# A change to a kernel

A Trainium2 kernel in raw Bass. Each change is traced through the code before it is run; then its result is given, and at the end why.

## The inputs

From the reference program:

~~~python
kernel_name = 'mk_gnn_preln_d1_gnn_r32_fc3a4d'
_drawn_inputs = setup_inputs
def setup_inputs(seed: int=0):
    np.random.seed(seed)
    _w = jnp.asarray
    def _rec_inputs():
        import jax
        import jax.numpy as jnp
        _gk = jax.random.key(seed)
        x = -0.0003713 + 1 * jax.random.normal(jax.random.fold_in(_gk, 1), (50000, 256), jnp.float32)
        src = jax.random.randint(jax.random.fold_in(_gk, 2), (25000,), 0, 50000, jnp.int32)
        dst = jax.random.randint(jax.random.fold_in(_gk, 3), (25000,), 0, 50000, jnp.int32)
        _o = jnp.argsort(dst, stable=True)
        src = src[_o]
        dst = dst[_o]
        edge_attr_64 = 0.000189758 + 1.00013 * jax.random.normal(jax.random.fold_in(_gk, 11), (25000, 64), jnp.float32)
        return (x, src, dst, edge_attr_64)
    x, src, dst, edge_attr_64 = _rec_inputs()
    def _L0_gnn_setup():
        import jax, jax.numpy as jnp
        import numpy as np
        N_NODES = 50000
        N_EDGES = 25000
        NODE_DIM = 256
        EDGE_DIM = 64
        HIDDEN = 512
        OUT_DIM = 256
        key = jax.random.key(seed)
        ks = jax.random.split(key, 6)
        node_features = jax.random.normal(ks[0], (N_NODES, NODE_DIM), dtype=jnp.float32)
        edge_index = jax.random.randint(ks[1], (2, N_EDGES), 0, N_NODES, dtype=jnp.int64)
        edge_features = jax.random.normal(ks[2], (N_EDGES, EDGE_DIM), dtype=jnp.float32)
        in_dim = EDGE_DIM + NODE_DIM
        W1 = jax.random.normal(ks[3], (in_dim, HIDDEN), dtype=jnp.float32) * (1.0 / np.sqrt(in_dim))
        b1 = jnp.zeros((HIDDEN,), dtype=jnp.float32)
        W2 = jax.random.normal(ks[4], (HIDDEN, OUT_DIM), dtype=jnp.float32) * (1.0 / np.sqrt(HIDDEN))
        b2 = jnp.zeros((OUT_DIM,), dtype=jnp.float32)
        return {'node_features': node_features, 'edge_index': edge_index, 'edge_features': edge_features, 'W1': W1, 'b1': b1, 'W2': W2, 'b2': b2}
    _L0_gnn_all = _L0_gnn_setup()
    _L0_gnn_in = {k: v for k, v in _L0_gnn_all.items() if k in ('W1', 'b1', 'W2', 'b2')}
    del _L0_gnn_all
    return {'x': x, 'src': src, 'dst': dst, 'edge_attr_64': edge_attr_64, 'L0_gnn_W1': _L0_gnn_in['W1'], 'L0_gnn_b1': _L0_gnn_in['b1'], 'L0_gnn_W2': _L0_gnn_in['W2'], 'L0_gnn_b2': _L0_gnn_in['b2']}
def setup_inputs(seed=0):
    import zlib
    import numpy as np
    out = dict(_drawn_inputs(seed))
    spreads = {'L0_gnn_b1': (0.0, 0.1), 'L0_gnn_b2': (0.0, 0.1)}
    factors = {}
    for name, (base, spread) in spreads.items():
        noise = np.random.default_rng([zlib.crc32(name.encode()), seed]).standard_normal(out[name].shape)
        drawn = base * np.exp(spread * noise) if base else spread * noise
        out[name] = jnp.asarray(drawn.astype(out[name].dtype))
    for name, factor in factors.items():
        out[name] = (out[name] * factor).astype(out[name].dtype)
    return out
~~~

## The kernel

This version passes the check below. Parts that the changes do not touch are left out, as marked.

~~~python
from contextlib import ExitStack
import concourse.bass as bass
from concourse import mybir
ALU = mybir.AluOpType
ACT = mybir.ActivationFunctionType
AX_X = mybir.AxisListType.X
F32 = mybir.dt.float32
F32R = mybir.dt.float32r
BF16 = mybir.dt.bfloat16
I32 = mybir.dt.int32
U32 = mybir.dt.uint32
P = 128
SUB = 4
TILE = SUB * P
EPS = 1e-5
def past(eng, sem, value):
    if not isinstance(value, int) or value > 0:
        eng.wait_ge(sem, value)
def build(nc, x, src, dst, edge_attr, w1, b1, w2, b2, out):
    N, D = x.shape
    E, DE = edge_attr.shape
    H = w1.shape[1]
    CD, CH = D // P, H // P
    assert w1.shape[0] == DE + D and w2.shape == (H, D) and 2 * DE == P and CD == 2 and CH == 4
    QP = 32
    QN = P // QP
    QF = D // QN
    MOVED = 16 * QN
    assert QF == CD * QP
    TILES = -(-N // TILE)
# ... lines 31 to 34 left out
    EP, GR = 125, 20
    ER_ = E // EP
    GP = ER_ // GR
    assert EP * GP * GR == E
    KS = SUB + 1
    CAP = E - P
    HALO = P
    EVEN = EP // 16 * 16
    WIDE = ER_ + 2 * HALO
# ... lines 44 to 47 left out
    with ExitStack() as ctx:
        def sb(name, shape, dt=F32):
            return ctx.enter_context(nc.sbuf_tensor(name, shape, dt))
        def ps(name, shape, dt=F32):
            return ctx.enter_context(nc.psum_tensor(name, shape, dt))
        def sem(name):
            return ctx.enter_context(nc.semaphore(name))
# ... lines 55 to 57 left out
        base = sb("base", [P, TILES, SUB])
        half = sb("half", [P, SUB])
        eps = sb("eps", [P, SUB])
        ones_bf = sb("ones_bf", [P, 1], BF16)
        ones_f = sb("ones_f", [P, 1])
# ... lines 63 to 92 stand in the diff
        X = [sb(f"X{b}", [P, SUB, D]) for b in range(2)]
        XB = [sb(f"XB{b}", [P, SUB, D]) for b in range(2)]
        O = [sb(f"O{b}", [P, SUB, D]) for b in range(2)]
        HN = [sb(f"HN{b}", [P, SUB, D]) for b in range(2)]
        HQ = [sb(f"HQ{b}", [P, SUB * QN, QF]) for b in range(2)]
        stats = [sb(f"stats{b}", [P, SUB, 6]) for b in range(2)]
        mv = [sb(f"mv{b}", [P, SUB, 2]) for b in range(2)]
        veps = [sb(f"veps{b}", [P, SUB]) for b in range(2)]
        negm = [sb(f"negm{b}", [P, SUB]) for b in range(2)]
        rstd = [sb(f"rstd{b}", [P, SUB]) for b in range(2)]
# ... lines 103 to 108 stand in the diff
        OH = [sb(f"OH{b}", [P, SUB, P], F32R) for b in range(2)]
        HT = sb("HT", [P, CD, TILE])
        HT_hi = [sb(f"HT_hi{b}", [P, CD, TILE], F32R) for b in range(2)]
        HT_lo = [sb(f"HT_lo{b}", [P, CD, TILE], F32R) for b in range(2)]
# ... lines 113 to 133 left out
        g_means_dram = nc.dram_tensor("g_means_dram", (N, DE), F32).ap()
        g_tab_dram = nc.dram_tensor("g_tab_dram", (N, 2), F32).ap()
        table_dram = nc.dram_tensor("table_dram", (E, 2), F32).ap()
        PA = ps("PA", [P, TILE])
        PS = ps("PS", [P, 2, 256])
        P1 = [ps(f"P1{i}", [P, TILE]) for i in range(4)]
        P2 = [ps(f"P2{i}", [P, 2 * D]) for i in range(2)]
        def bank(m):
            return P1[(m + 2) % CH]
        def out_bank(j):
            return (P2 + P1)[j]
        def nodes(t):
# ... lines 146 to 151 stand in the diff
        s_w = [sem(f"s_w{i}") for i in range(4)]
        s_b2 = sem("s_b2")
        s_dst = sem("s_dst")
        s_wide = sem("s_wide")
        s_dstw = sem("s_dstw")
# ... lines 157 to 175 stand in the diff
        s_rest = sem("s_rest")
        s_win = [sem(f"s_win{b}") for b in range(2)]
        s_xb = sem("s_xb")
        s_stats = sem("s_stats")
        s_mv = sem("s_mv")
        s_pool = sem("s_pool")
# ... lines 182 to 187 stand in the diff
        s_oh = sem("s_oh")
        s_sum = sem("s_sum")
        s_hq = [sem(f"s_hq{b}") for b in range(2)]
        s_th = sem("s_th")
        s_hhi = sem("s_hhi")
# ... lines 193 to 222 left out
        def into_quadrants(eng, b):
            for q in range(QN):
                eng.dma_start(HQ[b][q * QP:(q + 1) * QP, :, :],
                              HN[b][:, :, q * QF:(q + 1) * QF]).then_inc(s_hq[b], 16)
# ... lines 227 to 234 stand in the diff
                if isinstance(t, int) and t == TILES - 1:
                    sp.dma_start(X[b][0:PART, FULL, :], x[N - PART:N, :]).then_inc(s_rest, 16)
                    sp.wait_ge(s_rest, 16)
                    sp.dma_start(X[b][:, 0:FULL, :],
# ... lines 239 to 245 stand in the diff
                                                                     max_val=most)
                return values
            def load_windows(t, b):
                if isinstance(t, int):
                    past(sp, s_es, t - 1)
                    past(sp, s_rel, t - 1)
                where = start_i[0:1, t * KS:t * KS + SUB] if isinstance(t, int) else start_i[0:1, bass.ds(t * KS, SUB)]
                with sp.If(flag[0] == 0):
                    s = starts(where, CAP)
                    for k in range(SUB):
                        sp.dma_start(ER[b][:, k, :], edge_attr[bass.ds(s[k], P), :]).then_inc(s_win[b], 16)
                        sp.dma_start(DT[b][:, k, :], table_dram[bass.ds(s[k], P), :]).then_inc(s_win[b], 16)
                with sp.Else():
                    s = starts(where, N - P)
                    for k in range(SUB):
# ... lines 261 to 266 stand in the diff
                if isinstance(t, int) and t == TILES - 1:
                    sp.wait_ge(s_fin, SUB * t + FULL)
# ... lines 269 to 271 left out
                    sp.dma_start(out[N - PART:N, :], O[b][0:PART, FULL, :]).then_inc(s_out[b], 16)
                else:
# ... lines 274 to 302 stand in the diff
            sp.wait_ge(s_wide, 2)
            for first, n in ((0, EVEN), (EVEN, EP - 1 - EVEN)):
                after = bass.AP(dst.tensor, dst.offset + (first + 1) * ER_, [[ER_, n], [1, HALO]])
                sp.dma_start(dst_w[first:first + n, HALO + ER_:WIDE], after).then_inc(s_dstw, 16)
            for first, n in ((1, EVEN), (1 + EVEN, EP - 1 - EVEN)):
                ahead_of = bass.AP(dst.tensor, dst.offset + first * ER_ - HALO, [[ER_, n], [1, HALO]])
                sp.dma_start(dst_w[first:first + n, 0:HALO], ahead_of).then_inc(s_dstw, 16)
            sp.wait_ge(s_x[0], 16)
# ... lines 311 to 331 stand in the diff
            move(3, 1)
            store(1, 1)
            with sp.Fori(1, TILES // 2 - 2) as i:
                for h in range(2):
                    load_x(2 * i + (h + 3), (h + 3) % 2)
                    load_windows(2 * i + (h + 3), (h + 3) % 2)
# ... lines 338 to 346 left out
            sp.wait_ge(s_out[0], 16 * (TILES // 2))
            sp.wait_ge(s_out[1], 16 * (TILES // 2 + 1))
        @block.gpsimd
        def _(pool):
            def norm(t, b):
                pool.wait_ge(s_mv, SUB * t + SUB)
                past(pool, s_ln, SUB * (t - 1))
                pool.tensor_tensor(veps[b][:], mv[b][:, :, 1], eps[:], ALU.add).then_inc(s_pool, 1)
                pool.tensor_scalar(negm[b][:], mv[b][:, :, 0], -1.0, None, ALU.mult).then_inc(s_pool, 1)
                pool.wait_ge(s_pool, 3 * t + 2)
                pool.tensor_tensor(rstd[b][:], veps[b][:], half[:], ALU.pow).then_inc(s_pool, 1)
                pool.wait_ge(s_pool, 3 * t + 3)
# ... lines 359 to 366 stand in the diff
                pool.tensor_tensor(E_both[b][:, :, 1, :], ES[b][:], E_both[b][:, :, 0, :], ALU.subtract).then_inc(s_elo, 1)
# ... lines 368 to 374 stand in the diff
            pool.memset(ones_bf[:], 1.0).then_inc(s_const, 1)
            pool.memset(ones_f[:], 1.0).then_inc(s_const, 1)
# ... lines 377 to 409 stand in the diff
            with pool.If(flag != 0):
                zero = below[:, 0:GP // 2, :].rearrange("p a b -> p (a b)").bitcast(F32)
                width = zero.shape[1]
                pool.wait_ge(s_found, 1)
# ... lines 414 to 416 left out
                total = (N + EP) * (DE + 1)
                per = total // EP
                assert per * EP == total
                rows = flat.rearrange("(p r) -> p r", p=EP)
                pieces = [(a, min(a + width, per)) for a in range(0, per, width)]
                for a, z in pieces:
                    pool.dma_start(rows[:, a:z], zero[:, 0:z - a]).then_inc(s_gclear, 16)
# ... lines 424 to 431 left out
                with pool.Fori(0, SLOTS) as i:
# ... lines 433 to 436 left out
                    pool.indirect_dma_start(g_old[:], None, g_sums_dram[:, :],
                                            bass.IndirectOffsetOnAxis(ap=g_dst[:].bitcast(U32), axis=0)).then_inc(s_gold, 16)
# ... lines 439 to 444 left out
                with pool.Fori(0, BLOCKS) as i:
                    pool.dma_start(g_blk[:], g_sums_dram[bass.ds(i * (EP * NQ), EP * NQ), :]
                                   .rearrange("(p q) d -> p q d", p=EP)).then_inc(s_gn, 16)
                    pool.wait_ge(s_gnv, 3 * i + 3)
# ... lines 449 to 459 stand in the diff
            pool.tensor_tensor(w2_both[:, :, 1, :], w2_raw[:], w2_both[:, :, 0, :], ALU.subtract).then_inc(s_wlo, 1)
            norm(2, 0)
# ... lines 462 to 467 stand in the diff
            pool.wait_ge(s_oh, 3 * SUB)
            residual_in(2, 0)
# ... lines 470 to 481 left out
        def _(act):
            act.dma_start(X[0][:], x[0:TILE, :].rearrange("(j p) d -> p j d", p=P)).then_inc(s_x[0], 16)
            for q in range(QN):
                act.dma_start(w1_raw[q * QP:(q + 1) * QP, :, :],
                              w1[DE + q * QF:DE + (q + 1) * QF, :].rearrange("(c f) h -> f c h", f=QP)).then_inc(s_w[0], 16)
            act.dma_start(b2_row[:], b2.rearrange("(o d) -> o d", o=1).to_broadcast([P, D])).then_inc(s_b2, 16)
            def layernorm(t, b, js=range(SUB)):
# ... lines 489 to 495 stand in the diff
                    act.activation(into, rows, ACT.Relu, bias=shift[b][:, j:j + 1],
                                   scale=rstd[b][:, j:j + 1]).then_inc(s_ln, 1)
            def edges_high(t, b):
                act.wait_ge(s_es, t + 1)
                past(act, s_sum, t - 1)
                act.activation(E_both[b][:, :, 0, :], ES[b][:], ACT.Copy).then_inc(s_ehi, 1)
            def transposed_high(t, b):
                past(act, s_l1, CH * (t - 1))
                for c in range(CD):
                    act.wait_ge(s_th, 2 * t + c + 1)
                    act.activation(HT_hi[b][:, c, :], turned(t, c), ACT.Copy).then_inc(s_hhi, 1)
            def means_high(t):
                past(act, s_l1, CH * t)
                act.wait_ge(s_sum, t + 1)
                act.activation(QB[0:DE, :], PA[0:DE, :], ACT.Copy).then_inc(s_qhi, 1)
                act.wait_ge(s_qhi, 2 * t + 1)
                act.activation(QA[0:DE, :], QB[0:DE, :], ACT.Copy).then_inc(s_qhi, 1)
            def hidden_high(t):
                for m in range(CH):
                    act.wait_ge(s_l1, CH * t + m + 1)
# ... lines 516 to 538 stand in the diff
            means_high(1)
            edges_high(2, 0)
            hidden_high(1)
            transposed_high(2, 0)
            means_high(2)
# ... lines 544 to 555 left out
            hidden_high(TILES - 1)
        @block.vector
        def _(dve):
            def stat(t, b, js):
                if js[0] == 0:
# ... lines 561 to 571 stand in the diff
                if not isinstance(t, int):
                    ends(t, b)
                for j in range(SUB):
                    dve.bn_aggr(mv[b][:, j, :], stats[b][:, j, :]).then_inc(s_mv, 1)
            dve.memset(dst_w[0:1, 0:HALO], -1).then_inc(s_wide, 1)
            dve.memset(dst_w[96:EP, HALO + ER_:WIDE], 1 << 20).then_inc(s_wide, 1)
            dve.memset(QB[DE:P, :].bitcast(F32), 1.0).then_inc(s_ones, 1)
            dve.wait_ge(s_dst, 32)
            dve.tensor_copy(lasts[:], dst_w[:, HALO:HALO + ER_].rearrange("p (g r) -> p g r", r=GR)[:, :, GR - 1]).then_inc(s_srch, 1)
            dve.wait_ge(s_srch, 1)
            dve.wait_ge(s_const, 1)
# ... lines 583 to 610 stand in the diff
                    dve.wait_ge(s_hq[b], moved(t, b))
                dve.transpose(HT[:, c, :].rearrange("p (j n k) -> p k j n", j=SUB, k=QN),
                              HQ[b][:, :, c * QP:(c + 1) * QP].rearrange("p (k j) f -> p k j f", k=QN)).then_inc(s_th, 1)
            def transposed_low(t, b):
                for c in range(CD):
                    dve.wait_ge(s_hhi, 2 * t + c + 1)
                    if c == 0:
                        past(dve, s_l1, CH * (t - 1))
                    dve.tensor_tensor(HT_lo[b][:, c, :], turned(t, c), HT_hi[b][:, c, :], ALU.subtract).then_inc(s_hlo, 1)
            def means_low(t):
                dve.wait_ge(s_qhi, 2 * t + 1)
                dve.tensor_tensor(QA[DE:P, :], PA[0:DE, :], QB[0:DE, :], ALU.subtract).then_inc(s_qpart, 1)
                dve.wait_ge(s_qpart, t + 1)
                dve.tensor_tensor(QA[DE:P, 0:P], PA[DE:P, 0:P], QA[DE:P, 0:P], ALU.add).then_inc(s_qlo, 1)
# ... lines 625 to 629 left out
            def residual(t, b, j):
                dve.wait_ge(s_l2, SUB * t + j + 1)
                if j == 0:
                    dve.wait_ge(s_xb, t + 1)
                    past(dve, s_out[b], 16 * (t // 2) if isinstance(t, int) else 8 * t - 8 * b)
                some = slice(0, min(P, nodes(t).stop - j * P))
                dve.tensor_tensor(XB[b][some, j, :], out_bank(j)[some, D:2 * D], XB[b][some, j, :],
                                  ALU.add).then_inc(s_half, 1)
                dve.wait_ge(s_half, SUB * t + j + 1)
                dve.tensor_tensor(O[b][some, j, :], out_bank(j)[some, 0:D], XB[b][some, j, :], ALU.add).then_inc(s_fin, 1)
            def step(t, b, later=True, latest=True):
# ... lines 641 to 660 left out
                for j in groups(t)[1:]:
                    residual(t, b, j)
            dve.wait_ge(s_const, 6)
            dve.wait_ge(s_alike, 1)
            dve.tensor_tensor_scan(ahead[:, 0:HALO + ER_], alike[:, 0:HALO + ER_], alike[:, 0:HALO + ER_], 0.0,
                                   ALU.mult, ALU.add).then_inc(s_runs, 1)
# ... lines 667 to 683 stand in the diff
                    dve.wait_ge(s_gin, 32 * i + 32)
                    dve.tensor_copy(g_dstf[:], g_dst[:]).then_inc(s_gv, 1)
                    dve.wait_ge(s_gv, 9 * i + 1)
                    dve.tensor_scalar(g_row[:], iota_row[0:EP, 0:EP], 0.0, g_dstf[:], ALU.mult, ALU.add).then_inc(s_gv, 1)
                    dve.wait_ge(s_gp, 2 * i + 1)
                    dve.tensor_scalar(g_same[:], PA[0:EP, 0:EP], g_dstf[:], None, ALU.is_equal).then_inc(s_gv, 1)
                    dve.tensor_scalar(g_earlier[:], iota_row[0:EP, 0:EP], part_id[0:EP, :], None, ALU.is_lt).then_inc(s_gv, 1)
                    dve.wait_ge(s_gv, 9 * i + 4)
                    dve.tensor_tensor(g_earlier[:], g_earlier[:], g_same[:], ALU.mult).then_inc(s_gv, 1)
                    dve.wait_ge(s_gv, 9 * i + 5)
                    dve.tensor_reduce(g_count[:], g_earlier[:], AX_X, ALU.max).then_inc(s_gv, 1)
                    dve.scalar_tensor_tensor(out=g_move[:], in0=part_id[0:EP, :], scalar=float(N), in1=g_dstf[:],
                                             op0=ALU.add, op1=ALU.subtract).then_inc(s_gv, 1)
                    dve.wait_ge(s_gv, 9 * i + 7)
                    dve.scalar_tensor_tensor(out=g_idx[:], in0=g_move[:], scalar=g_count[:], in1=g_dstf[:],
                                             op0=ALU.mult, op1=ALU.add).then_inc(s_gv, 1)
                    dve.wait_ge(s_gold, 16 * i + 16)
                    dve.wait_ge(s_gp, 2 * i + 2)
                    dve.tensor_tensor(g_new[:], g_old[:], PS[0:EP, 0, 0:DE + 1], ALU.add).then_inc(s_gv, 1)
                with dve.Fori(0, BLOCKS) as i:
                    dve.wait_ge(s_gn, 16 * i + 16)
                    dve.tensor_scalar(g_cnt[:], g_blk[:, :, DE:DE + 1], 1.0, None, ALU.max).then_inc(s_gnv, 1)
                    dve.wait_ge(s_gnv, 3 * i + 1)
                    dve.reciprocal(g_rcp[:], g_cnt[:]).then_inc(s_gnv, 1)
# ... lines 708 to 713 stand in the diff
                for j in range(SUB):
# ... lines 715 to 727 stand in the diff
            onehot(1, 1)
            means_low(1)
            for j in range(SUB):
                residual(0, 0, j)
            ends(2, 0)
# ... lines 733 to 736 left out
            aggregate(3, 1)
            hidden_low(1, CH - 1)
            transpose(2, 0, 0)
            transpose(2, 0, 1)
            transposed_low(2, 0)
# ... lines 742 to 749 stand in the diff
                    step(2 * i + h, h)
            step(TILES - 2, 0, latest=False)
            step(TILES - 1, 1, later=False, latest=False)
        @block.tensor
        def _(pe):
            found = PS[:].rearrange("p a b -> p (a b)")
            pe.wait_ge(s_const, 3)
            for g in range(GP):
                pe.wait_ge(s_below, g + 1)
# ... lines 759 to 766 stand in the diff
                past(pe, s_qhi, 2 * t)
                past(pe, s_qlo, t)
                pe.matmul(PA[:, 0:P], E_both[b][:, 0, :, :].rearrange("p a d -> p (a d)"), OH[b][:, 0, :],
                          start=True, stop=True)
                for k in groups(t)[1:]:
                    cols = slice(k * P, (k + 1) * P)
                    pe.matmul(PA[0:DE, cols], E_both[b][:, k, 0, :], OH[b][:, k, :], start=(k == 1), stop=False)
                    last = pe.matmul(PA[0:DE, cols], E_both[b][:, k, 1, :], OH[b][:, k, :], start=False,
                                     stop=(k == groups(t)[-1]))
                last.then_inc(s_sum, 1)
            def layer1_nodes(t, b, m):
# ... lines 778 to 781 left out
                cols = slice(m * P, (m + 1) * P)
# ... lines 783 to 786 left out
            def layer1_means(t, m):
# ... lines 788 to 790 left out
                cols = slice(m * P, (m + 1) * P)
                pe.matmul(bank(m)[:, nodes(t)], wa_hi[:, cols], QA[:, nodes(t)], start=False, stop=False)
                pe.matmul(bank(m)[:, nodes(t)], wb_lo[:, cols], QB[:, nodes(t)], start=False, stop=True).then_inc(s_l1, 1)
            def layer2(t):
                for j, ms in ((0, (0, 1, 2)), (1, (0, 1, 2)), (0, (3,)), (1, (3,)), (2, (0, 1, 2, 3)), (3, (0, 1, 2, 3))):
                    if j not in groups(t):
                        continue
                    rows = slice(j * P, min((j + 1) * P, nodes(t).stop))
# ... lines 799 to 810 left out
            def step(t, b, later=True):
                for m in range(CH):
# ... lines 813 to 815 left out
                    if m == 1 and later and not (isinstance(t, int) and t < 2):
                        edge_means(t + 1, 1 - b)
                if isinstance(t, int) and t == 0:
# ... lines 819 to 826 stand in the diff
                    pe.wait_ge(s_ln, SUB * t + j + 1)
                    for c in range(CD):
                        last = pe.transpose(P2[c][:, j * P:(j + 1) * P], HN[t][:, j, c * P:(c + 1) * P], ident[:])
# ... lines 830 to 858 stand in the diff
                for h in range(2):
                    step(2 * i + h, h)
            step(TILES - 2, 0)
            step(TILES - 1, 1, later=False)
# ... lines 863 to 879 left out
~~~

## The check

Each version is built for the chip and then run in the instruction-level simulator with its race detector on. The run must end, and the outputs must be finite and agree with the reference within bounds. A version can fail by a data race, a semaphore race, a deadlock, NaN or inf, wrong values, a read of memory that it has not written, or a refusal by the build. The simulator fills memory that was never written with NaN and refuses most reads of bytes that still belong to an earlier tile. The race detector takes semaphore waits and drains, with what follows from them, as order. Queue order serves between TensorE's matmuls and transposes, except in the row-tile case below; on another engine it does not order a compute instruction's write after an earlier compute instruction's read, whatever the distance. It also counts as data races, when nothing orders them, two engines on one PSUM bank and 32-partition quadrant, reads included; two matmuls from different row tiles of one tiling mode into one bank and quadrant; and two Pool instructions in which different Q7 cores both read or both write the same 16 partitions, the cores being counted from each operand's start partition. A wait on an engine's compute instruction covers its earlier compute instructions. Most reads of SBUF or PSUM bytes last written under another tensor's name are refused, padding included.

## Change 1, to the kernel above

~~~diff
--- before.py
+++ after.py
@@ -63,30 +63,28 @@
         b2_row = sb("b2_row", [P, D])
         w1_raw = sb("w1_raw", [P, CD, H])
         wa_raw = sb("wa_raw", [P, H])
-        b1_raw = sb("b1_raw", [P, H])
+        ab_raw = sb("ab_raw", [P, H])
         w2_raw = sb("w2_raw", [P, CH, D])
         w1_hi = sb("w1_hi", [P, CD, H], F32R)
         w1_lo = sb("w1_lo", [P, CD, H], F32R)
         wa_hi = sb("wa_hi", [P, H], F32R)
         wb_lo = sb("wb_lo", [P, H], F32R)
-        b1_hi = sb("b1_hi", [P, H], F32R)
+        ab_hi = sb("ab_hi", [P, H], F32R)
         w2_both = sb("w2_both", [P, CH, 2, D], F32R)
         dst_w = sb("dst_w", [EP, WIDE], I32)
+        dst_f = sb("dst_f", [EP, WIDE])
         alike = sb("alike", [EP, WIDE])
         ahead = sb("ahead", [EP, WIDE])
         behind = sb("behind", [EP, WIDE])
-        total = sb("total", [EP, ER_])
         table = sb("table", [EP, ER_, 2])
         lasts = sb("lasts", [EP, GP])
         thresholds = sb("thresholds", [EP, TILES, KS])
         below = sb("below", [EP, GP, KS * TILES], BF16)
-        dst_f = sb("dst_f", [EP, WIDE])
         rise = sb("rise", [EP, WIDE - 1])
         least = sb("least", [EP, 1])
         fall = sb("fall", [EP, 1])
-        start_f = sb("start_f", [1, KS * TILES])
         start_i = sb("start_i", [1, KS * TILES], I32)
-        end_f = sb("end_f", [1, TILES, SUB])
+        rank_f = sb("rank_f", [1, KS * TILES])
         reach = sb("reach", [1, TILES, SUB])
         longest = sb("longest", [1, 1])
         flag_i = sb("flag_i", [1, 1], I32)
@@ -103,6 +101,7 @@
         shift = [sb(f"shift{b}", [P, SUB]) for b in range(2)]
         ER = [sb(f"ER{b}", [P, SUB, DE]) for b in range(2)]
         DT = [sb(f"DT{b}", [P, SUB, 2]) for b in range(2)]
+        share = [sb(f"share{b}", [P, SUB]) for b in range(2)]
         rel = [sb(f"rel{b}", [P, SUB]) for b in range(2)]
         ES = [sb(f"ES{b}", [P, SUB, DE]) for b in range(2)]
         E_both = [sb(f"E_both{b}", [P, SUB, 2, DE], F32R) for b in range(2)]
@@ -146,6 +145,10 @@
             return slice(0, LAST if isinstance(t, int) and t == TILES - 1 else TILE)
         def groups(t):
             return range(GROUPS if isinstance(t, int) and t == TILES - 1 else SUB)
+        def rows_of(t, b):
+            if isinstance(t, int) and t == 2:
+                return HQ[1][:].rearrange("p (j q) f -> p j (q f)", j=SUB)
+            return X[b][:]
         def turned(t, c):
             return P2[c][:] if isinstance(t, int) and t < 2 else HT[:, c, :]
         s_const = sem("s_const")
@@ -157,19 +160,21 @@
         s_alike = sem("s_alike")
         s_rise = sem("s_rise")
         s_ones = sem("s_ones")
+        s_turned = sem("s_turned")
         s_target = sem("s_target")
         s_runs = sem("s_runs")
         s_table = sem("s_table")
         s_tabled = sem("s_tabled")
+        s_again = sem("s_again")
         s_whi = sem("s_whi")
         s_wlo = sem("s_wlo")
         s_wblo = sem("s_wblo")
         s_below = sem("s_below")
         s_fall = sem("s_fall")
         s_fallen = sem("s_fallen")
+        s_ranks = sem("s_ranks")
         s_found = sem("s_found")
         s_srch = sem("s_srch")
-        s_first = sem("s_first")
         s_starti = sem("s_starti")
         s_start = sem("s_start")
         s_x = [sem(f"s_x{b}") for b in range(2)]
@@ -182,6 +187,7 @@
         s_norm = sem("s_norm")
         s_ln = sem("s_ln")
         s_rel = sem("s_rel")
+        s_share = sem("s_share")
         s_ehi = sem("s_ehi")
         s_es = sem("s_es")
         s_elo = sem("s_elo")
@@ -227,8 +233,9 @@
         @block.sync
         def _(sp):
             def load_x(t, b):
-                past(sp, s_ln, SUB * (t - 1))
-                past(sp, s_xb, t - 1)
+                if not (isinstance(t, int) and t == 2):
+                    past(sp, s_ln, SUB * (t - 1))
+                    past(sp, s_xb, t - 1)
                 if not isinstance(t, int):
                     past(sp, s_es, t - 1)
                     past(sp, s_rel, t - 1)
@@ -239,7 +246,7 @@
                                  x[t * TILE:N - PART, :].rearrange("(j p) d -> p j d", p=P)).then_inc(s_x[b], 16)
                 else:
                     rows = x[t * TILE:(t + 1) * TILE, :] if isinstance(t, int) else x[bass.ds(t * TILE, TILE), :]
-                    sp.dma_start(X[b][:], rows.rearrange("(j p) d -> p j d", p=P)).then_inc(s_x[b], 16)
+                    sp.dma_start(rows_of(t, b), rows.rearrange("(j p) d -> p j d", p=P)).then_inc(s_x[b], 16)
             flag = []
             def starts(where, most):
                 _, values = nc.values_load_multi_w_load_instructions(where, engines=[mybir.EngineType.SP], min_val=0,
@@ -261,6 +268,8 @@
                         sp.dma_start(ER[b][:, k, :], g_means_dram[bass.ds(s[k], P), :]).then_inc(s_win[b], 16)
                         sp.dma_start(DT[b][:, k, :], g_tab_dram[bass.ds(s[k], P), :]).then_inc(s_win[b], 16)
             def move(t, b):
+                if isinstance(t, int) and t == 3:
+                    sp.wait_ge(s_xb, 3)
                 sp.wait_ge(s_ln, SUB * t + SUB)
                 into_quadrants(sp, b)
             def store(t, b):
@@ -274,29 +283,30 @@
                     sp.wait_ge(s_fin, SUB * t + SUB)
                     rows = out[t * TILE:(t + 1) * TILE, :] if isinstance(t, int) else out[bass.ds(t * TILE, TILE), :]
                     sp.dma_start(rows.rearrange("(j p) d -> p j d", p=P), O[b][:]).then_inc(s_out[b], 16)
-            def search_windows(b):
-                with sp.If(flag[0] == 0):
-                    s = starts(start_i[0:1, 0:SUB], CAP)
-                    for k in range(SUB):
-                        sp.dma_start(ER[b][:, k, :], edge_attr[bass.ds(s[k], P), :]).then_inc(s_win[b], 16)
-                    sp.wait_ge(s_target, 2)
-                    sp.wait_ge(s_table, 1)
-                    into = table_dram.rearrange("(p r) o -> p r o", p=EP)
-                    for rows in (slice(0, EVEN), slice(EVEN, EP)):
-                        sp.dma_start(into[rows, :, :], table[rows, :, :]).then_inc(s_tabled, 16)
-                    load_x(2, 0)
-                    sp.wait_ge(s_tabled, 32)
-                    for k in range(SUB):
-                        sp.dma_start(DT[b][:, k, :], table_dram[bass.ds(s[k], P), :]).then_inc(s_win[b], 16)
-                with sp.Else():
-                    load_x(2, 0)
+            def first_windows(b):
+                s = starts(start_i[0:1, 0:SUB], CAP)
+                for k in (0, 1):
+                    sp.dma_start(ER[b][:, k, :], edge_attr[bass.ds(s[k], P), :]).then_inc(s_win[b], 16)
+                sp.wait_ge(s_target, 1)
+                sp.wait_ge(s_table, 1)
+                into = table_dram.rearrange("(p r) o -> p r o", p=EP)
+                for rows in (slice(0, EVEN), slice(EVEN, EP)):
+                    sp.dma_start(into[rows, :, :], table[rows, :, :]).then_inc(s_tabled, 16)
+                for k in (2, 3):
+                    sp.dma_start(ER[b][:, k, :], edge_attr[bass.ds(s[k], P), :]).then_inc(s_win[b], 16)
+                sp.wait_ge(s_tabled, 32)
+                for k in range(SUB):
+                    sp.dma_start(DT[b][:, k, :], table_dram[bass.ds(s[k], P), :]).then_inc(s_win[b], 16)
+            def first_again(b):
+                with sp.If(flag[0] != 0):
+                    sp.wait_ge(s_win[b], 128)
                     sp.wait_ge(s_gout, 16 * BLOCKS)
                     sp.wait_ge(s_gid, 16)
                     sp.wait_ge(s_gst, 1)
                     s = starts(start_i[0:1, 0:SUB], N - P)
                     for k in range(SUB):
-                        sp.dma_start(ER[b][:, k, :], g_means_dram[bass.ds(s[k], P), :]).then_inc(s_win[b], 16)
-                        sp.dma_start(DT[b][:, k, :], g_tab_dram[bass.ds(s[k], P), :]).then_inc(s_win[b], 16)
+                        sp.dma_start(ER[b][:, k, :], g_means_dram[bass.ds(s[k], P), :]).then_inc(s_again, 16)
+                        sp.dma_start(DT[b][:, k, :], g_tab_dram[bass.ds(s[k], P), :]).then_inc(s_again, 16)
             for rows in (slice(0, EVEN), slice(EVEN, EP)):
                 sp.dma_start(dst_w[rows, HALO:HALO + ER_],
                              dst.rearrange("(p r) -> p r", p=EP)[rows, :]).then_inc(s_dst, 16)
@@ -311,21 +321,24 @@
             for a in range(2):
                 sp.dma_start(wa_raw[a * DE:(a + 1) * DE, :], w1[0:DE, :]).then_inc(s_w[1], 16)
             sp.wait_ge(s_const, 7)
+            sp.dma_start(ab_raw[0:DE, :], w1[0:DE, :]).then_inc(s_w[2], 16)
             for p in (64, 96):
-                sp.dma_start(b1_raw[p:p + 1, :], b1.rearrange("(o h) -> o h", o=1)).then_inc(s_w[2], 16)
+                sp.dma_start(ab_raw[p:p + 1, :], b1.rearrange("(o h) -> o h", o=1)).then_inc(s_w[2], 16)
             load_x(1, 1)
             for a in range(2):
                 sp.dma_start(w2_raw[:, 2 * a:2 * a + 2, :],
                              w2[2 * a * P:2 * (a + 1) * P, :].rearrange("(c p) d -> p c d", p=P)).then_inc(s_w[3], 16)
+            load_x(2, 0)
             sp.wait_ge(s_starti, 1)
+            first_windows(0)
             sp.wait_ge(s_start, 1)
             flag.append(sp.value_load(flag_i[0:1, 0:1], min_val=0, max_val=1 << 20))
-            search_windows(0)
+            first_again(0)
             load_windows(1, 1)
             load_windows(2, 0)
+            load_windows(3, 1)
+            load_x(3, 1)
             move(2, 0)
-            load_x(3, 1)
-            load_windows(3, 1)
             store(0, 0)
             load_windows(4, 0)
             load_x(4, 0)
@@ -359,8 +372,9 @@
                 pool.tensor_tensor(shift[b][:], negm[b][:], rstd[b][:], ALU.mult).then_inc(s_norm, 1)
             def edges_scaled(t, b):
                 pool.wait_ge(s_win[b], 128 * (t // 2 + 1) if isinstance(t, int) else 64 * t + (128 - 64 * b))
+                pool.wait_ge(s_share, t + 1)
                 past(pool, s_elo, t - 1)
-                pool.tensor_tensor(ES[b][:], ER[b][:], DT[b][:, :, 1:2].to_broadcast([P, SUB, DE]),
+                pool.tensor_tensor(ES[b][:], ER[b][:], share[b][:].unsqueeze(2).to_broadcast([P, SUB, DE]),
                                    ALU.mult).then_inc(s_es, 1)
             def edges_low(t, b):
                 pool.wait_ge(s_ehi, t + 1)
@@ -368,7 +382,7 @@
             def residual_in(t, b):
                 past(pool, s_fin, SUB * (t - 1))
                 pool.wait_ge(s_x[b], 16 * (t // 2 + 1) if isinstance(t, int) else 8 * t + (16 - 8 * b))
-                pool.tensor_tensor(XB[b][:], X[b][:], b2_row[:].unsqueeze(1).to_broadcast([P, SUB, D]),
+                pool.tensor_tensor(XB[b][:], rows_of(t, b), b2_row[:].unsqueeze(1).to_broadcast([P, SUB, D]),
                                    ALU.add).then_inc(s_xb, 1)
             pool.iota(thresholds[:], pattern=[[TILE, TILES], [P, KS]], base=0, channel_multiplier=0,
                       allow_small_or_imprecise_dtypes=True).then_inc(s_const, 1)
@@ -377,33 +391,28 @@
             pool.memset(half[:], -0.5).then_inc(s_const, 1)
             pool.memset(eps[:], EPS).then_inc(s_const, 1)
             pool.memset(alike[:, 0:1], 0.0).then_inc(s_const, 1)
-            pool.memset(b1_raw[:], 0.0).then_inc(s_const, 1)
+            pool.memset(ab_raw[:], 0.0).then_inc(s_const, 1)
             pool.memset(ident[:], 0.0).then_inc(s_const, 1)
             pool.wait_ge(s_const, 8)
             pool.affine_select(out=ident[:], in_=ident[:], compare_op=ALU.not_equal, fill=1.0, base=0,
                                pattern=[[-1, P]], channel_multiplier=1).then_inc(s_const, 1)
-            pool.wait_ge(s_dst, 32)
-            pool.wait_ge(s_dstw, 64)
-            pool.tensor_copy(dst_f[:], dst_w[:]).then_inc(s_target, 1)
-            pool.wait_ge(s_target, 1)
-            pool.tensor_tensor(rise[:], dst_f[:, 1:WIDE], dst_f[:, 0:WIDE - 1], ALU.subtract).then_inc(s_rise, 1)
-            pool.tensor_copy(table[:, :, 0], dst_f[:, HALO:HALO + ER_]).then_inc(s_target, 1)
-            pool.wait_ge(s_b2, 16)
-            pool.wait_ge(s_x[0], 16)
-            pool.wait_ge(s_target, 2)
-            residual_in(0, 0)
-            pool.wait_ge(s_xb, 1)
-            pool.wait_ge(s_first, 1)
-            pool.tensor_copy(start_i[:], start_f[:]).then_inc(s_starti, 1)
             pool.iota(iota_row[:], pattern=[[1, P]], base=0, channel_multiplier=0,
                       allow_small_or_imprecise_dtypes=True).then_inc(s_const, 1)
             pool.iota(part_id[:], pattern=[[0, 1]], base=0, channel_multiplier=1,
                       allow_small_or_imprecise_dtypes=True).then_inc(s_const, 1)
             pool.iota(base[:], pattern=[[TILE, TILES], [P, SUB]], base=0, channel_multiplier=0,
                       allow_small_or_imprecise_dtypes=True).then_inc(s_const, 1)
+            pool.memset(ab_hi[:].bitcast(F32), 0.0).then_inc(s_const, 1)
+            pool.wait_ge(s_turned, 3)
+            pool.tensor_tensor(rise[:], dst_f[:, 1:WIDE], dst_f[:, 0:WIDE - 1], ALU.subtract).then_inc(s_rise, 1)
+            pool.tensor_copy(table[:, :, 0], dst_f[:, HALO:HALO + ER_]).then_inc(s_target, 1)
             norm(0, 0)
+            pool.wait_ge(s_table, 1)
             pool.wait_ge(s_whi, 1)
             pool.tensor_tensor(w1_lo[:], w1_raw[:], w1_hi[:], ALU.subtract).then_inc(s_wlo, 1)
+            pool.wait_ge(s_whi, 4)
+            pool.wait_ge(s_const, 13)
+            pool.tensor_tensor(wb_lo[:], ab_raw[:], ab_hi[:], ALU.subtract).then_inc(s_wblo, 1)
             norm(1, 1)
             pool.wait_ge(s_start, 1)
             flag = pool.value_load(flag_i[0:1, 0:1], min_val=0, max_val=1 << 20)
@@ -449,11 +458,7 @@
                     pool.dma_start(g_means_dram[bass.ds(i * (EP * NQ), EP * NQ), :]
                                    .rearrange("(p q) d -> p q d", p=EP), g_mean[:]).then_inc(s_gout, 16)
                     pool.wait_ge(s_gout, 16 * i + 16)
-            pool.wait_ge(s_whi, 3)
-            pool.tensor_tensor(wb_lo[0:DE, :], wa_raw[0:DE, :], wa_hi[0:DE, :], ALU.subtract).then_inc(s_wblo, 1)
-            pool.wait_ge(s_wblo, 1)
-            pool.tensor_tensor(wb_lo[96:P, :], b1_raw[96:P, :], b1_hi[96:P, :], ALU.subtract).then_inc(s_wblo, 1)
-            pool.wait_ge(s_wblo, 2)
+                pool.wait_ge(s_again, 128)
             edges_scaled(0, 0)
             edges_low(0, 0)
             pool.wait_ge(s_whi, 5)
@@ -462,6 +467,8 @@
             edges_scaled(1, 1)
             edges_low(1, 1)
             pool.wait_ge(s_oh, 2 * SUB)
+            pool.wait_ge(s_b2, 16)
+            residual_in(0, 0)
             residual_in(1, 1)
             edges_scaled(2, 0)
             edges_low(2, 0)
@@ -489,7 +496,7 @@
                 past(act, s_hq[b], moved(t - 2, b))
                 act.wait_ge(s_norm, t + 1)
                 for j in js:
-                    rows, into = X[b][:, j, :], HN[b][:, j, :]
+                    rows, into = rows_of(t, b)[:, j, :], HN[b][:, j, :]
                     if isinstance(t, int) and t < 2:
                         rows = rows.rearrange("p (q c f) -> p q c f", q=QN, c=CD)
                         into = into.rearrange("p (c q f) -> p q c f", q=QN, c=CD)
@@ -516,23 +523,33 @@
                     if m == 0:
                         past(act, s_l2, SUB * t)
                     act.activation(H1_hi[:, m, nodes(t)], bank(m)[:, nodes(t)], ACT.Relu).then_inc(s_1hi, 1)
+            act.wait_ge(s_dst, 32)
+            act.activation(dst_f[:, HALO:HALO + ER_], dst_w[:, HALO:HALO + ER_], ACT.Copy).then_inc(s_turned, 1)
+            act.wait_ge(s_dstw, 64)
+            for cols in (slice(0, HALO), slice(HALO + ER_, WIDE)):
+                act.activation(dst_f[:, cols], dst_w[:, cols], ACT.Copy).then_inc(s_turned, 1)
             act.wait_ge(s_rise, 1)
             act.activation(alike[:, 1:WIDE], rise[:], ACT.Relu, bias=ones_f[0:EP, :], scale=-1.0).then_inc(s_alike, 1)
+            found = PS[:].rearrange("p a b -> p (a b)")
+            act.wait_ge(s_found, 1)
+            act.wait_ge(s_starti, 1)
+            act.activation(rank_f[:], found[0:1, 0:KS * TILES], ACT.Copy).then_inc(s_ranks, 1)
             act.wait_ge(s_w[0], 16 * QN)
             act.activation(w1_hi[:], w1_raw[:], ACT.Copy).then_inc(s_whi, 1)
             act.wait_ge(s_w[1], 32)
             act.activation(wa_hi[:], wa_raw[:], ACT.Copy).then_inc(s_whi, 1)
-            act.wait_ge(s_w[2], 32)
-            act.activation(b1_hi[DE:P, :], b1_raw[DE:P, :], ACT.Copy).then_inc(s_whi, 1)
-            act.activation(wb_lo[64:96, :], b1_raw[64:96, :], ACT.Copy).then_inc(s_whi, 1)
+            act.wait_ge(s_w[2], 48)
+            act.wait_ge(s_const, 13)
+            act.activation(ab_hi[96:P, :], ab_raw[96:P, :], ACT.Copy).then_inc(s_whi, 1)
+            act.activation(ab_hi[0:DE, :], ab_raw[0:DE, :], ACT.Copy).then_inc(s_whi, 1)
             layernorm(0, 0)
             transposed_high(0, 0)
-            layernorm(1, 1)
             act.wait_ge(s_w[3], 32)
             act.activation(w2_both[:, :, 0, :], w2_raw[:], ACT.Copy).then_inc(s_whi, 1)
+            layernorm(1, 1)
             edges_high(0, 0)
+            means_high(0)
             transposed_high(1, 1)
-            means_high(0)
             hidden_high(0)
             edges_high(1, 1)
             layernorm(2, 0)
@@ -561,11 +578,13 @@
                     dve.wait_ge(s_x[b], 16 * (t // 2 + 1) if isinstance(t, int) else 8 * t + (16 - 8 * b))
                     past(dve, s_mv, SUB * (t - 1))
                 for j in js:
-                    dve.bn_stats(stats[b][:, j, :], X[b][:, j, :]).then_inc(s_stats, 1)
+                    dve.bn_stats(stats[b][:, j, :], rows_of(t, b)[:, j, :]).then_inc(s_stats, 1)
             def ends(t, b):
                 dve.wait_ge(s_win[b], 128 * (t // 2 + 1) if isinstance(t, int) else 64 * t + (128 - 64 * b))
                 first = base[:, t, :] if isinstance(t, int) else base[:, bass.ds(t, 1), :].rearrange("p o j -> p (o j)")
                 dve.tensor_tensor(rel[b][:], DT[b][:, :, 0], first, ALU.subtract).then_inc(s_rel, 1)
+                past(dve, s_es, t - 1)
+                dve.reciprocal(share[b][:], DT[b][:, :, 1]).then_inc(s_share, 1)
             def aggregate(t, b):
                 past(dve, s_norm, t - 1)
                 dve.wait_ge(s_stats, SUB * t + SUB)
@@ -583,28 +602,12 @@
             for g in range(GP):
                 dve.tensor_scalar(below[:, g, :], thresholds[:].rearrange("p t k -> p (t k)"), lasts[:, g:g + 1],
                                   None, ALU.is_gt).then_inc(s_below, 1)
-            dve.wait_ge(s_rise, 1)
-            dve.tensor_reduce(least[:], rise[:, HALO:HALO + ER_], AX_X, ALU.min).then_inc(s_srch, 1)
-            dve.wait_ge(s_srch, 2)
-            dve.tensor_scalar(fall[:], least[:], 0.0, None, ALU.is_lt).then_inc(s_fall, 1)
+            stat(0, 0, range(SUB))
+            aggregate(0, 0)
             found = PS[:].rearrange("p a b -> p (a b)")
             dve.wait_ge(s_found, 1)
-            dve.tensor_scalar(start_f[:], found[0:1, 0:KS * TILES], float(GR), float(CAP), ALU.mult,
-                              ALU.min).then_inc(s_first, 1)
-            dve.tensor_scalar(end_f[:], found[0:1, 0:KS * TILES].rearrange("p (t k) -> p t k", k=KS)[:, :, 1:KS],
-                              float(GR), float(E - GR), ALU.mult, ALU.min).then_inc(s_srch, 1)
-            dve.wait_ge(s_first, 1)
-            dve.wait_ge(s_srch, 3)
-            dve.tensor_tensor(reach[:], end_f[:], start_f[:].rearrange("p (t k) -> p t k", k=KS)[:, :, 0:SUB],
-                              ALU.subtract).then_inc(s_srch, 1)
-            dve.wait_ge(s_srch, 4)
-            dve.tensor_reduce(longest[:], reach[:].rearrange("p t k -> p (t k)"), AX_X, ALU.max).then_inc(s_srch, 1)
-            dve.wait_ge(s_srch, 5)
-            dve.wait_ge(s_fallen, 1)
-            dve.scalar_tensor_tensor(out=flag_i[:], in0=longest[:], scalar=float(P - GR), in1=PA[0:1, 0:1],
-                                     op0=ALU.is_gt, op1=ALU.add).then_inc(s_start, 1)
-            stat(0, 0, range(SUB))
-            aggregate(0, 0)
+            dve.tensor_scalar(start_i[:], found[0:1, 0:KS * TILES], float(GR), float(CAP), ALU.mult,
+                              ALU.min).then_inc(s_starti, 1)
             def transpose(t, b, c):
                 if c == 0:
                     past(dve, s_hlo, 2 * t)
@@ -667,17 +670,31 @@
             dve.tensor_tensor_scan(behind[:, WIDE - 2:HALO - 1:-1], alike[:, WIDE - 1:HALO:-1],
                                    alike[:, WIDE - 1:HALO:-1], 0.0, ALU.mult, ALU.add).then_inc(s_runs, 1)
             dve.wait_ge(s_runs, 2)
-            dve.scalar_tensor_tensor(out=total[:], in0=ahead[:, HALO:HALO + ER_], scalar=1.0,
-                                     in1=behind[:, HALO:HALO + ER_], op0=ALU.add, op1=ALU.add).then_inc(s_runs, 1)
-            dve.wait_ge(s_runs, 3)
-            dve.reciprocal(table[:, :, 1], total[:]).then_inc(s_table, 1)
+            dve.scalar_tensor_tensor(out=table[:, :, 1], in0=ahead[:, HALO:HALO + ER_], scalar=1.0,
+                                     in1=behind[:, HALO:HALO + ER_], op0=ALU.add, op1=ALU.add).then_inc(s_table, 1)
+            dve.tensor_reduce(least[:], rise[:, HALO:HALO + ER_], AX_X, ALU.min).then_inc(s_srch, 1)
+            dve.wait_ge(s_srch, 2)
+            dve.tensor_scalar(fall[:], least[:], 0.0, None, ALU.is_lt).then_inc(s_fall, 1)
+            ranks = found[0:1, 0:KS * TILES].rearrange("p (t k) -> p t k", k=KS)
+            dve.wait_ge(s_ranks, 1)
+            dve.scalar_tensor_tensor(out=reach[:], in0=ranks[:, :, 1:KS], scalar=1.0,
+                                     in1=rank_f[:].rearrange("p (t k) -> p t k", k=KS)[:, :, 0:SUB],
+                                     op0=ALU.mult, op1=ALU.subtract).then_inc(s_srch, 1)
+            dve.wait_ge(s_srch, 3)
+            dve.tensor_reduce(longest[:], reach[:].rearrange("p t k -> p (t k)"), AX_X, ALU.max).then_inc(s_srch, 1)
             stat(1, 1, range(SUB))
             aggregate(1, 1)
+            transposed_low(0, 0)
+            dve.wait_ge(s_srch, 4)
+            dve.wait_ge(s_fallen, 1)
+            dve.scalar_tensor_tensor(out=flag_i[:], in0=longest[:], scalar=float((P - GR) // GR), in1=PA[0:1, 0:1],
+                                     op0=ALU.is_gt, op1=ALU.add).then_inc(s_start, 1)
             dve.wait_ge(s_start, 1)
             flag = dve.value_load(flag_i[0:1, 0:1], min_val=0, max_val=1 << 20)
             with dve.If(flag != 0):
                 dve.wait_ge(s_const, 12)
                 dve.wait_ge(s_starti, 1)
+                dve.wait_ge(s_win[0], 128)
                 dve.tensor_scalar(start_i[:], thresholds[0:1].rearrange("p t k -> p (t k)"), float(N - P), None,
                                   ALU.min).then_inc(s_gst, 1)
                 with dve.Fori(0, SLOTS) as i:
@@ -708,6 +725,7 @@
                     dve.wait_ge(s_gnv, 3 * i + 2)
                     dve.tensor_tensor(g_mean[:], g_blk[:, :, 0:DE], g_rcp[:].to_broadcast([EP, NQ, DE]),
                                       ALU.mult).then_inc(s_gnv, 1)
+                dve.wait_ge(s_again, 128)
             def onehot(t, b):
                 dve.wait_ge(s_rel, t + 1)
                 past(dve, s_sum, t - 1)
@@ -715,13 +733,12 @@
                     dve.tensor_scalar(OH[b][:, j, :], iota_row[:], rel[b][:, j:j + 1], None,
                                       ALU.is_equal).then_inc(s_oh, 1)
             dve.wait_ge(s_const, 12)
-            transposed_low(0, 0)
+            ends(0, 0)
+            onehot(0, 0)
             stat(2, 0, range(SUB))
             aggregate(2, 0)
-            ends(0, 0)
-            onehot(0, 0)
+            means_low(0)
             transposed_low(1, 1)
-            means_low(0)
             for m in range(CH):
                 hidden_low(0, m)
             ends(1, 1)
@@ -742,8 +759,7 @@
             means_low(2)
             ends(3, 1)
             onehot(3, 1)
-            residual(1, 1, 0)
-            for j in range(1, SUB):
+            for j in range(SUB):
                 residual(1, 1, j)
             with dve.Fori(1, TILES // 2 - 1) as i:
                 for h in range(2):
@@ -759,8 +775,6 @@
                 last = pe.matmul(found[0:1, 0:KS * TILES], ones_bf[0:EP, :], below[:, g, :], start=(g == 0),
                                  stop=(g == GP - 1))
             last.then_inc(s_found, 1)
-            pe.wait_ge(s_fall, 1)
-            pe.matmul(PA[0:1, 0:1], ones_f[0:EP, :], fall[:], start=True, stop=True).then_inc(s_fallen, 1)
             def edge_means(t, b):
                 pe.wait_ge(s_oh, SUB * t + SUB)
                 pe.wait_ge(s_elo, t + 1)
@@ -819,8 +833,6 @@
                     pe.wait_ge(s_whi, 5)
                     pe.wait_ge(s_wlo, 2)
                 layer2(t)
-            pe.wait_ge(s_start, 1)
-            flag = pe.value_load(flag_i[0:1, 0:1], min_val=0, max_val=1 << 20)
             pe.wait_ge(s_const, 9)
             def turn(t):
                 for j in range(SUB):
@@ -830,29 +842,33 @@
                         if j == SUB - 1:
                             last.then_inc(s_th, 1)
             turn(0)
+            pe.wait_ge(s_fall, 1)
+            pe.matmul(PA[0:1, 0:1], ones_f[0:EP, :], fall[:], start=True, stop=True).then_inc(s_fallen, 1)
+            pe.wait_ge(s_whi, 1)
+            for c in range(CD):
+                pe.wait_ge(s_hhi, c + 1)
+                for m in range(CH):
+                    pe.matmul(bank(m)[:], w1_hi[:, c, m * P:(m + 1) * P], HT_hi[0][:, c, :], start=(c == 0), stop=False)
+            pe.wait_ge(s_wlo, 1)
+            for c in range(CD):
+                for m in range(CH):
+                    pe.matmul(bank(m)[:], w1_lo[:, c, m * P:(m + 1) * P], HT_hi[0][:, c, :], start=False, stop=False)
+            pe.wait_ge(s_start, 1)
+            flag = pe.value_load(flag_i[0:1, 0:1], min_val=0, max_val=1 << 20)
             with pe.If(flag != 0):
                 with pe.Fori(0, SLOTS) as i:
                     pe.wait_ge(s_gv, 9 * i + 2)
                     pe.transpose(PA[0:EP, 0:EP], g_row[:], ident[0:EP, 0:EP]).then_inc(s_gp, 1)
                     pe.wait_ge(s_gv, 9 * i + 3)
                     pe.matmul(PS[0:EP, 0, 0:DE + 1], g_same[:], g_edges[:], start=True, stop=True).then_inc(s_gp, 1)
-            pe.wait_ge(s_whi, 1)
-            for c in range(CD):
-                pe.wait_ge(s_hhi, c + 1)
-                for m in range(CH):
-                    pe.matmul(bank(m)[:], w1_hi[:, c, m * P:(m + 1) * P], HT_hi[0][:, c, :], start=(c == 0), stop=False)
+            edge_means(0, 0)
             pe.wait_ge(s_hlo, 2)
             turn(1)
-            pe.wait_ge(s_wlo, 1)
-            for c in range(CD):
-                for m in range(CH):
-                    pe.matmul(bank(m)[:], w1_lo[:, c, m * P:(m + 1) * P], HT_hi[0][:, c, :], start=False, stop=False)
-            edge_means(0, 0)
             for c in range(CD):
                 for m in range(CH):
                     pe.matmul(bank(m)[:], w1_hi[:, c, m * P:(m + 1) * P], HT_lo[0][:, c, :], start=False, stop=False)
             pe.wait_ge(s_ones, 1)
-            pe.wait_ge(s_wblo, 2)
+            pe.wait_ge(s_wblo, 1)
             step(0, 0)
             step(1, 1)
             with pe.Fori(1, TILES // 2 - 1) as i:
~~~

### Trace

1. The diff, in order.
   - Buffers: `b1_raw`/`b1_hi` become `ab_raw`/`ab_hi`. `total`, `start_f` and `end_f` go. `rank_f` and `share` come.
   - `rows_of`: tile 2's input lives in `HQ[1]`.
   - Semaphores: `s_turned`, `s_again`, `s_ranks`, `s_share` added, `s_first` dropped.
   - SP: `load_x(2, 0)` loses its waits, `move(3)` gains `s_xb`, `search_windows` is split into `first_windows` and `first_again`, three `ab_raw` DMAs, `load_x(3, 1)` moves.
   - Pool: constants earlier, `dst_f` cast removed, one `wb_lo` subtraction, `edges_scaled` uses `share`, `residual_in(0, 0)` later.
   - ACT: casts `dst_f`, copies ranks, writes `ab_hi`, reorders.
   - DVE: writes `start_i`, counts into `table`, new `reach`, flag later, reciprocal in `ends`.
   - PE: fall matmul after `turn(0)`, layer-1 matmuls before the flag, `edge_means(0)` before `turn(1)`.

2. Does `HQ[1]` have another user when tile 2 arrives? Its shape is [128, 16, 64], viewed as [128, 4, 256], the size of X. Tiles 0 and 1 go through `turn` into P2, so the first quadrant write to it is `move(3, 1)`. That waits `s_xb >= 3` (residual_in 0, 1, 2) and `s_ln >= 16`. The latter follows layernorm(2), which follows `s_norm` 3, `s_mv` 12 and `s_stats` 12. All three readers have finished before the overwrite.

3. Can `s_x[0]` be met by the wrong DMA? X tile 0 supplies 16. SP executes `sp.wait_ge(s_x[0], 16)` before issuing `load_x(2, 0)`, so 16 means tile 0 and 32 means tile 2. `load_x(4, 0)` waits `s_ln >= 12` and `s_xb >= 3`, after tile 2 landed and after the late `residual_in(0, 0)` read X[0]. `load_x(3, 1)` has `s_ln >= 8`, `s_xb >= 2`. The counts stay distinct.

4. `dst_f`: ACT waits `s_dst` 32, casts the middle, waits `s_dstw` 64 (four DMAs), then casts both halos. The DVE memsets precede those DMAs by `s_wide` 2, which orders the untouched corners too. Values up to 1<<20 are exact in fp32. Pool waits `s_turned` 3, the exact number of increments. `s_target` now totals 1 and SP asks 1. DVE reads `rise` after `s_alike`, itself after `s_rise`.

5. Constants: thresholds 1, ones_bf 2, ones_f 3, half 4, eps 5, alike 6, ab_raw 7, ident 8, affine 9, iota_row 10, part_id 11, base 12, ab_hi 13. SP's `s_const` 7 puts the DMAs after the memset; three DMAs give `s_w[2]` 48. ACT waits 48 and 13 before writing `ab_hi[96:P]` and `[0:DE]`; starts 96 and 0 cover 32 and 64 partitions.

6. Is `wb_lo` the same matrix? Rows 0 to 63 are w1 minus its high part. Row 64 is b1 minus a memset zero, rounded to F32R on output. Row 96 is b1 minus its high part. Other rows are 0 - 0. QB rows 64 to 127 are ones, so the bias is b1 high plus low, as before. Pool waits `s_whi` 4 (w1_hi, wa_hi, two ab_hi) and `s_const` 13. `w2_both` high stays `s_whi` 5, and PE's `s_wblo` 1 matches one increment.

7. Window search: `start_i` is written by DVE as int32 from integers bounded by CAP = 24872, all exact. Thresholds number 490, within PS's 512 columns. ACT copies ranks after `s_starti`, so DVE and ACT reads of the PS bank do not overlap. DVE's `reach` reads PS after `s_ranks`, with one PSUM input and `rank_f` in SBUF. Does the test stay equal? (128-20)//20 = 5, so a difference of 6 flags (120 > 108) and 5 does not (100). Without the clamps the difference can only be as large or larger near the end, about 64 edges per 128 nodes there; a raised flag would merely select the general path. `s_srch` counts 1 lasts, 2 least, 3 reach, 4 longest, each waited on.

8. Shares: `table[:, :, 1]` holds ahead + 1 + behind, at least 1. `ends` takes the reciprocal of DT's column after `s_win`. Can DT[0] be refilled under it? `load_windows(2, 0)` waits `s_es` 1, and Pool's scale waits `s_share` 1, so the reciprocal is covered. `share[b]` is rewritten only after `s_es >= t-1`, covering tile t-2's Pool read. The general path's table writer is partly unprinted; it previously served as the multiplier directly.

9. `start_i` overwrite on a raised flag: DVE waits `s_win[0]` 128, which follows SP's register loads. `first_again` uses `s_again`, 8 × 16 = 128, waited by Pool and DVE. On the fast path `s_win[0]` gets exactly 8 DMAs, then 256 for tile 2 after `s_es` 1. The table reads wait `s_tabled` 32.

10. Is there a cycle at startup?
    - DVE: stat/aggregate 0, start_i, scans, table, fall, reach, stat/aggregate 1, `transposed_low(0)`. This needs `s_hhi` 2, thus turn(0), layernorm(0), norm(0), `s_mv` 4, already given.
    - ACT's weight copies need `s_w` and `s_const` 13, both early.
    - PE then meets `s_fall`, giving `s_fallen`; `s_wlo` 1 needs `s_table`, earlier on DVE. `s_start` follows.
    - Pool's norm(1) needs `s_mv` 8, before the flag. The chain advances.

11. After the flag: DVE ends(0)/onehot(0) give `s_share` 1 and `s_oh` 4. Pool gives es 1, ACT gives ehi 1 after layernorm(1), Pool gives elo 1, and PE runs edge_means(0). `means_high(0)` then frees `means_low(0)`. turn(1) needs `s_hlo` 2 and `s_ln` 8, both earlier. Pool's later `s_share` 2 comes from ends(1) after hidden_low(0), whose inputs (`s_wblo`, qhi, qlo, hlo) do not depend on es 2. `residual_in(0)` waits `s_oh` 8 and DVE's residual(0) follows onehot(1). SP's `load_windows(3, 1)` waits es 2 and rel 2, independent of `move(2)`. No cycle appears.

12. PSUM: the fall matmul writes PA, read by DVE after `s_fallen`. edge_means(0) rewrites PA after PE's `s_start` wait. turn(1) overwrites P2 after `s_hlo` 2, which covers ACT's reads through `s_hhi`. Layer-1 groups stay open in P1 while PE writes P2, PA and PS; the Trainium skill says `first_mm` clears only its own bank, so their bits survive. ACT's PA read ends at `s_qhi` 1 before DVE's.

13. Middle loop: `ends(t)` already waits `s_win`, issued after `s_es >= t-1`, so its new wait adds no dependency. Pool's new wait on `s_share` couples it to DVE's ends. The Pool loop is left out, so its order is not shown; the printed start has each ends ahead of anything needing that scale. SBUF growth is negative.

14. No fault stands. The riskiest new access is the DMA of tile 2 into `HQ[1]`, closed by `sp.wait_ge(s_xb, 3)` with `s_ln` 16. The unprinted Pool loop against `s_share` leaves some doubt. The forecast is a pass.

Verdict before the run: it passes the check (chance of passing: 85 in 100).

### Result

The version passed the check.

## Why change 1 passed

A near version failed with a data race:

~~~text
PsumBankConflict: PSUM bank conflict (core 0): DVE READ(PS) and the earlier Activation READ(PS) both use PSUM bank 1, partitions 0-31, and nothing orders them: the earlier instruction is Activation instruction #11 and engine DVE is only synchronized with Activation instructions through #0.
Prior Instruction I-1831 : ACT Activation wait:S[s_found]>=1 out=[dt.float32@rank_f_set:[[490, 1], [1, 490]]] in=[dt.float32@PS_set:[[512, 1], [1, 490]], 0, 1, 0] func=ActivationFunctionType.Copy  update:S[s_ranks]++1
[cut]
~~~

From that version to this one:

~~~diff
--- before.py
+++ after.py
@@ -533,4 +533,5 @@
             found = PS[:].rearrange("p a b -> p (a b)")
             act.wait_ge(s_found, 1)
+            act.wait_ge(s_starti, 1)
             act.activation(rank_f[:], found[0:1, 0:KS * TILES], ACT.Copy).then_inc(s_ranks, 1)
             act.wait_ge(s_w[0], 16 * QN)
~~~

The easiest break is the bank of `PS`. The search result `found` in `PS` is now read by two engines. DVE forms `start_i` from `found[0:1, 0:KS * TILES]` after `s_found`, and ACT copies the same columns to `rank_f`, also after `s_found`. Alone, those waits order both reads after PE but not against each other.

`act.wait_ge(s_starti, 1)` closes that: ACT's copy starts only after DVE's `start_i` instruction has completed. DVE's next read of `PS`, for `reach`, follows `dve.wait_ge(s_ranks, 1)`, so the three reads form the chain DVE, ACT, DVE.

The near version lacks only that line. Its message shows the copy with `wait:S[s_found]>=1` alone and reports two reads of `PS`, bank 1, partitions 0-31, unordered. The DVE instruction is cut off; likely it is the one that writes `start_i`, since `reach` waits for `s_ranks`.

The rule comes from the check's text and the message, and the Trainium skill's PSUM page agrees: two engines on one bank and quadrant collide, reads included. In the kernel before the change only DVE read `found`, and on one engine no such conflict exists. A chip run was not made.

The trace in hindsight. The forecast was right. Step 7 decided it: it gave the chain `s_starti`, copy, `s_ranks`, `reach`. Step 14 ranked the tile 2 load into `HQ[1]` as riskiest; its guard is real, but the near run broke at `PS`.

Step 7 is false in "the difference can only be as large or larger": with both ranks at 1250 the clamped difference was 24980 - 24872 = 108 and the new one is 0. Since 108 is not above 108, that case raises no flag either way, so the conclusion survives.

Step 13's doubt over the left-out Pool loop and `s_share` is settled for this run. Step 8's doubt about the partly unprinted table writer concerns the general path and is not settled by a run that need not take it.

To carry over. When a change makes a second engine read a PSUM result that another engine already reads, check that one of the two reads waits for the other and not only for the matmul that wrote it.
